# A change to a kernel

A Trainium2 kernel in raw Bass. Each change is traced through the code before it is run; then its result is given, and at the end why.

## The inputs

From the reference program:

~~~python
kernel_name = 'mk_decoder_postln_d2_seqx_r8_b56b14'
~~~

The reference program's inputs, by name, type and shape:

~~~text
x: float32 [4, 512, 128]
ctx_1024: float32 [4, 77, 128]
mask_BxSxS2_bf0: bool [4, 512, 77]
mask_Bx1xSxS2_ik1: int32 [4, 1, 512, 77]
L0_attn_in_proj_weight: float32 [384, 128]
L0_attn_in_proj_bias: float32 [384]
L0_attn_rel_pos_keys: float32 [33, 128]
L0_attn_out_w: float32 [128, 128]
L0_attn_out_b: float32 [128]
L0_xattn_Wq: float32 [128, 128]
L0_xattn_Wk: float32 [128, 128]
L0_xattn_Wv: float32 [128, 128]
L0_xattn_Wo: float32 [128, 128]
L0_ffn_ln_g: float32 [128]
L0_ffn_ln_b: float32 [128]
L0_ffn_bn_g: float32 [128]
L0_ffn_bn_b: float32 [128]
L0_ffn_bn_mean: float32 [128]
L0_ffn_bn_var: float32 [128]
L0_ffn_Wr: float32 [128, 8]
L0_ffn_br: float32 [8]
L0_ffn_W_down: float32 [8, 128, 64]
L0_ffn_b_down: float32 [8, 64]
L0_ffn_W_up: float32 [8, 64, 128]
L0_ffn_b_up: float32 [8, 128]
L1_attn_Wq: float32 [128, 128]
L1_attn_bq: float32 [128]
L1_attn_Wk: float32 [128, 128]
L1_attn_bk: float32 [128]
L1_attn_Wv: float32 [128, 128]
L1_attn_bv: float32 [128]
L1_attn_Wproj: float32 [16, 128]
L1_attn_log_bandwidth: float32 [16]
L1_xattn_WQ_w: float32 [128, 128]
L1_xattn_WQ_b: float32 [128]
L1_xattn_WK_w: float32 [128, 128]
L1_xattn_WK_b: float32 [128]
L1_xattn_WV_w: float32 [128, 128]
L1_xattn_WV_b: float32 [128]
L1_xattn_WO_w: float32 [128, 128]
L1_xattn_WO_b: float32 [128]
L1_ffn_ln1_w: float32 [2, 128]
L1_ffn_ln1_b: float32 [2, 128]
L1_ffn_ln2_w: float32 [2, 128]
L1_ffn_ln2_b: float32 [2, 128]
L1_ffn_wq: float32 [2, 128, 128]
L1_ffn_wk: float32 [2, 128, 128]
L1_ffn_wv: float32 [2, 128, 128]
L1_ffn_wo: float32 [2, 128, 128]
L1_ffn_bq: float32 [2, 128]
L1_ffn_bk: float32 [2, 128]
L1_ffn_bv: float32 [2, 128]
L1_ffn_bo: float32 [2, 128]
L1_ffn_gate_w: float32 [2, 128, 8]
L1_ffn_gate_b: float32 [2, 8]
L1_ffn_e_w1: float32 [2, 8, 128, 512]
L1_ffn_e_b1: float32 [2, 8, 512]
L1_ffn_e_w2: float32 [2, 8, 512, 128]
L1_ffn_e_b2: float32 [2, 8, 128]
~~~

## The kernel

This version passes the check below. Parts that the changes do not touch are left out, as marked.

~~~python
from contextlib import ExitStack
import numpy as np
import concourse.bass as bass
from concourse import mybir
F32 = mybir.dt.float32
BF16 = mybir.dt.bfloat16
I32 = mybir.dt.int32
U8 = mybir.dt.uint8
ALU = mybir.AluOpType
ACT = mybir.ActivationFunctionType
AX = mybir.AxisListType.X
B, S, D = 4, 512, 128
H, HD = 16, 8
T = S // 128
K2 = 77
E = 8
DFF = 512
# ... lines 18 to 24 left out
GROUP = 4
G = H // GROUP
PAIRS = G // 2
VW = 32
OW = HD + 1
# ... lines 30 to 32 left out
MAX_ROWS = 61
# ... lines 34 to 39 left out
WA = ["a_q", "a_k", "a_v", "a_o"]
# ... lines 41 to 61 left out
    at = step - KEY_FROM - 15
# ... lines 63 to 65 left out
    for step in range(SELF_STEPS):
# ... lines 67 to 79 left out
    at = step - CROSS_EXP[j] - 6
# ... lines 81 to 85 left out
    for step in range(CROSS_STEPS):
# ... lines 87 to 96 left out
_LN = {"stats": 1, "rstd": 1, "ln": T}
# ... lines 98 to 105 left out
COUNTS = {
# ... lines 107 to 109 left out
    "W": {},
    "X0": {**_CROSS, "turned": 3, "ctx_loaded": 16, "cxt": 1, "mstacked": 16 * G},
# ... lines 112 to 119 stand in the diff
    "M1": {**_MOE, "stats": 2, "rstd": 2, "ln": 2 * T, "zb": 1, "pick": 2, "picked0": 16, "picked1": 16, "up": 2 * NB,
           "hid": 2 * NB, "down": 3, "acc": 3, "res": 1, "stored": 16},
}
ROUND = ["X0", "F0", "BU", "X1", "S0", "M0", "S1", "M1"]
LANES = 2
ORDER = {
    "SP":
    "2fa516bc1ff006fe01ac5fc06a67fe422f01ff801fe01ac5fc06a648",
    "PE":
    "9455c0fcd8fffffe3c207039e07fc7ff9ff0fffce4400000000042eb6fdaf6cc333e4d502402dfffebffe0920496cbdad657"
    "6bbaffffffe4d08000000040000a8ed5ffff800d6b773d576b73a8eb4d15b2db5acd87dadb67dc1cfe84d040000208880556"
    "faaaaaaaaaaaaaab555552aab55404a81d5ffffe00a9addaeab6da7cc8faaa56d6d96b361fedb35b7703fa13410000080400"
    "03dbfaaa0360ffbf7bf7ffffe3ffc3fe07ffe1c8100000202000000113aeefdd7db3e435409001ff36dff5fff424c24cb55c"
    "bdbf97fdffff96900000225000000000ff6b7ff80155776baadb69f323eaa95b5b65acd87fb6cd6ddc0fe84d040000208880"
    "556faaaaaaaa555555555555555555502541d5ffffe00aab5daeab6da7cc8faaa56d6d96b361fedb376e703fa13410000080"
    "40003dbfaaa8000",
    "ACT":
    "c33336ffe001fe0f7dfbf8f9000002eb7aeaaaa906ffc7000fc76cdbfdfc8000407fffe00001fffc07dad932aeba6badfcf8"
    "400200c1ee90d5aaaaaaaa817fffe00001fff80fd6aaaab6bab5d5fcf840020005ed807ffcf800fffffffc100080800b6df5"
    "eaa9037fe078007fc755ff7f4012ffff800000001fff80fd6aaaab6bab5d5fcf8400200c1ee90d555555555415ffff00001f"
    "ff80fd6aaaab6bab5d9fcf840020005edc00",
    "POOL":
    "81fc72729f98547ffff800007fff800ffe333338cf33cfffc006000007fffe00007fff800ff8f333398f3cf3ffc00400001f"
    "8c63707f21c1ffffe00001fffe003fe3cccce63cf3cfff001800001ffff80001fffe003fe3cccce63cf3cfff0010000060",
    "DVE":
    "257096a955f47ffd9483fffffc00000007fad4a69ab8d4aa952f57ded57e505c66d8d99fffe0612190000ba07caffffa012a"
    "9555552b4a0007f21c8aaf7c1caffffe804aa52aaaa5aa8001fe807f361ffdf57fffff802828c000007e686955b96a92a5d2"
    "febdb93fe30c33366ffff061219206000605df95fff002aa52aaaa5aa8001fc8722abde872bffffa024a94aaaa96aa0007fa"
    "01fe00",
}
def weave(streams, order):
    for s in streams:
        next(s)
    for n in f"{int('1' + order, 16):b}"[1:]:
# ... lines 154 to 157 left out
class Lane:
    def __init__(self, nc, ctx, u, sb, psum):
# ... lines 160 to 164 left out
        for kind, _ in self.stages:
            self.base.append(dict(total))
# ... lines 167 to 172 stand in the diff
        self.qs32 = sb(f"qs{u}", [128, 2048])
        self.qs = self.qs32[:].bitcast(BF16).rearrange("p (h n) -> p h n", h=H // 2)
        self.ks32 = low
        self.ks = low.bitcast(BF16).rearrange("p (h n) -> p h n", h=H)
        self.spare = low
        self.bumps = self.high[:, 2048:4096].rearrange("p (t h n) -> p t h n", t=T, h=H)
        self.probs = self.high.rearrange("p (r n) -> p r n", r=SLOTS)
        self.dist = [arena[:, n * 2048:(n + 1) * 2048].rearrange("p (t n) -> p t n", t=T) for n in range(3)]
        self.hb = self.high.rearrange("p (e c n) -> p e c n", e=2, c=NB)
        self.chosen = low[:, 0:2 * CHOSEN].rearrange("p (e n) -> p e n", e=2)
        self.osb = region
# ... lines 184 to 186 left out
        self.res = flat[:, 1536:2048]
        self.x5 = sb(f"x5_{u}", [128, T, 128])
        self.nrm = sb(f"nrm{u}", [128, T, 128])
        self.ft = sb(f"ft{u}", [128, S])
        self.q32 = sb(f"q32_{u}", [128, S])
        self.k32 = sb(f"k32_{u}", [128, S])
# ... lines 193 to 201 stand in the diff
        self.cks = self.ckeys[:, 0:H * K2].rearrange("p (h n) -> p h n", h=H)
        self.cvalues = sb(f"cvalues{u}", [K2, VALUES])
# ... lines 204 to 221 left out
        self.rstd = sb(f"rstd{u}", [128, T])
        self.rmax = sb(f"rmax{u}", [128, T, H])
# ... lines 224 to 232 stand in the diff
        self.lm = flat[:, 832:872].rearrange("p (n t) -> p n t", n=10)
        self.wds = flat[:, 0:HH]
# ... lines 235 to 247 left out
    def sem(self, name):
        if name not in self.sems:
            self.sems[name] = self.ctx.enter_context(self.nc.semaphore(f"l{self.u}_{name}"))
        return self.sems[name]
class First:
    def __init__(self, b, banks, prod, x5, nrm, ft, q32, k32, a_v, rest):
        self.b, self.banks, self.ft, self.q32, self.k32 = b, banks, ft, q32, k32
        self.prod, self.x5, self.nrm, self.a_v = (m.rearrange("p (t n) -> p t n", t=T) for m in (prod, x5, nrm, a_v))
# ... lines 256 to 260 left out
class Place:
    def __init__(self, lane, n):
        self.lane, (self.kind, self.b) = lane, lane.stages[n]
        self.base = lane.base[n]
    def at(self, name, n):
        return self.lane.sem(name), self.base.get(name, 0) + n
    def last(self, name):
        return self.at(name, COUNTS[self.kind][name])
def build(nc, A, out):
    with ExitStack() as ctx:
        def sb(name, shape, dt=F32):
            return ctx.enter_context(nc.sbuf_tensor(f"sb_{name}", shape, dt))
        named = {}
        def sem(name):
            if name not in named:
                named[name] = ctx.enter_context(nc.semaphore(name))
            return named[name]
        psum = ctx.enter_context(nc.psum_tensor("banks", [128, 8, 512], F32))
        w = sb("w", [128, len(W), 128])
        cols = sb("cols", [128, len(C)])
# ... lines 281 to 291 stand in the diff
        ident = sb("ident", [128, 128])
        identb = sb("identb", [128, 128], BF16)
# ... lines 294 to 303 stand in the diff
        wup = sb("wup", [HH + 1, E, 128])
# ... lines 305 to 308 left out
        half = sb("half", [128, T])
# ... lines 310 to 312 left out
        lanes = [Lane(nc, ctx, u, sb, psum) for u in range(LANES)]
# ... lines 314 to 319 stand in the diff
                self.engine, self.sem, self.n = engine, sem(name), 0
# ... lines 321 to 324 left out
        def col(name):
            return cols[:, C[name]:C[name] + 1]
# ... lines 327 to 341 left out
        def norm_vector(dve, L, p, src, dst, n=0, after=None):
# ... lines 343 to 348 left out
        def moments(L, src, of=None):
# ... lines 350 to 361 left out
        def norm_pool(pool, L, p, n=0):
# ... lines 363 to 372 left out
        def project_tokens(dst, feat, weights, n=128):
            for t in range(T):
                i = nc.tensor.matmul(dst[:, t * n:(t + 1) * n], feat[:, t * 128:(t + 1) * 128], weights,
                                     start=True, stop=True)
            return i
# ... lines 378 to 426 left out
        def split_max(pool, L, p, g):
            negmax, res = (b[:, :, g * GROUP:(g + 1) * GROUP].rearrange("p t (s f) -> p t f s", f=2)
                           for b in (L.negmax, L.mres))
            part = L.mparts[:, g % 2]
# ... lines 431 to 445 left out
        def max_rows(act, L, p, src, g):
            act.wait_ge(*p.at("mturned", g + 1))
            if g >= 2:
                if p.kind == "X1":
# ... lines 450 to 462 stand in the diff
            return p.at({"max": "maxed", "turn": "mrows", "key": "probs"}[what], n + 1)
# ... lines 464 to 470 left out
        def finish_tensor(pe, L, p, acc, ring, wo):
            yield
            for pair in range(2):
                for two in range(PAIRS):
                    if pair or two:
                        yield
                    pe.wait_ge(*p.at("osb", two + 1))
# ... lines 478 to 482 left out
                i.then_inc(L.sem("spread"), 1)
# ... lines 484 to 487 left out
            i.then_inc(L.sem("turned"), 1)
# ... lines 489 to 494 left out
            nc.scalar.activation(L.ft[:], ring[2], ACT.Copy).then_inc(L.sem("ft"), 1)
# ... lines 496 to 520 left out
                turn(f.banks[0], f.x5).then_inc(L.sem("turned"), 1)
# ... lines 522 to 566 left out
                nc.scalar.activation(f.ft, f.banks[0], ACT.Copy).then_inc(L.sem("ft"), 1)
# ... lines 568 to 587 left out
                nc.scalar.activation(f.ft, f.banks[1], ACT.Copy).then_inc(L.sem("ft"), 1)
# ... lines 589 to 598 left out
        def first_vector(dve, L, p):
# ... lines 600 to 615 left out
                    .then_inc(L.sem("values"), 1)
# ... lines 617 to 629 left out
            for t in range(T):
                yield
                if t == 0:
                    dve.wait_ge(*p.last("values"))
                for f in L.firsts:
                    nc.vector.tensor_tensor(f.prod[:, t, :].rearrange("p (a d) -> p a d", d=HD),
                                            f.a_v.rearrange("p s (h d) -> p (s h) d", d=HD),
                                            f.sm[:, t, :, :].rearrange("p s h -> p (s h)").unsqueeze(2)
                                            .to_broadcast([128, 4 * H, HD]), ALU.mult).then_inc(L.sem("att"), 1)
            for n, f in enumerate(L.firsts):
# ... lines 640 to 642 left out
                nc.vector.tensor_tensor(f.x5, tok(f.banks[0]), f.nrm, ALU.add).then_inc(L.sem("res"), 1)
                yield
                dve.wait_ge(*p.at("res", n + 1))
# ... lines 646 to 651 left out
        def fuse_tensor(pe, L, p):
            b0, b1_, b2_, b3 = L.banks
# ... lines 654 to 679 stand in the diff
            dve_chain(nc.vector.tensor_scalar(bw[:, 1, :], bw[:, 0, :], -1.0, None, ALU.mult))
            nc.vector.tensor_tensor(bw[:, 1, :], bw[:, 1, :], bw[:, 0, :], ALU.min).then_inc(sem("w_negabs"), 1)
# ... lines 682 to 686 left out
            dve_chain(nc.vector.scalar_tensor_tensor(out=bw[:, 4, :], in0=bw[:, 0, :], scalar=0.0,
                                                     in1=bw[:, 3, :], op0=ALU.max, op1=ALU.add))
# ... lines 689 to 700 stand in the diff
            nc.scalar.activation(bw[:, 2, :], bw[:, 1, :], ACT.Exp).then_inc(sem("w_exp"), 1)
            act.wait_ge(sem("w_exp"), 1)
            nc.scalar.activation(bw[:, 3, :], bw[:, 2, :], ACT.Ln, bias=1.0).then_inc(sem("w_ln"), 1)
# ... lines 704 to 742 left out
        def cross_tensor(pe, L, p):
            j = int(p.kind == "X1")
            b0, b1_, b2_, b3 = L.banks
# ... lines 746 to 749 left out
                pe.wait_ge(sem("w_done"), 1)
# ... lines 751 to 755 left out
            turn(b0, xall[:, p.b]).then_inc(L.sem("turned"), 1)
# ... lines 757 to 759 left out
                nc.tensor.transpose(b3[:, 0:K2], L.cx[:], ident[0:K2, 0:K2]).then_inc(L.sem("turned"), 1)
# ... lines 761 to 767 left out
            nc.tensor.matmul(b1_, weight(f"x{j}_q"), L.ft[:], start=True, stop=True).then_inc(L.sem("q"), 1)
# ... lines 769 to 790 left out
            def less_maximum(h):
                if h % GROUP == 0:
# ... lines 793 to 799 stand in the diff
                pe.wait_ge(*p.at("probs", GROUP * (g + 1)))
                if g and g % 2 == 0:
                    pe.wait_ge(*p.at("osb", g // 2))
# ... lines 803 to 806 left out
                last.then_inc(L.sem("pv"), 1)
            yield
            pe.wait_ge(*p.at("k32", 1))
            pe.wait_ge(*p.at("q32", 1))
            pe.wait_ge(*p.at("values", 1))
            pe.wait_ge(*p.at("masks", 1))
            pe.wait_ge(*p.last("cleared"))
            pe.wait_ge(*p.last("k_first"))
            pe.wait_ge(*p.last("q_first"))
            for step in range(CROSS_STEPS):
                yield
                if step == T:
                    pe.wait_ge(*p.last("q_rest"))
                if step < G * T:
                    max_bank(step)
# ... lines 822 to 840 left out
        def cross_scalar(act, L, p):
            j = int(p.kind == "X1")
            b0, b1_, b2_, b3 = L.banks
# ... lines 844 to 848 left out
                nc.scalar.activation(L.ft[:], b0, ACT.Copy).then_inc(L.sem("ft"), 1)
# ... lines 850 to 854 left out
                nc.scalar.activation(L.ck32, b2_[:, 0:K2], ACT.Copy).then_inc(L.sem("k32"), 1)
            else:
                act.wait_ge(*p.at("turned", 1))
                nc.scalar.activation(L.ft[:], b0, ACT.Copy).then_inc(L.sem("ft"), 1)
                yield
                act.wait_ge(*p.at("k", 1))
                nc.scalar.activation(L.ck32, b2_[:, 0:K2], ACT.Identity, bias=col("x1_k"))\
                    .then_inc(L.sem("k32"), 1)
            yield
            act.wait_ge(*p.at("q", 1))
            nc.scalar.activation(L.q32[:], b1_, ACT.Identity, bias=(sc[:, 0:1] if j else 0.0), scale=SCALE)\
                .then_inc(L.sem("q32"), 1)
            for step in range(CROSS_STEPS):
# ... lines 868 to 873 left out
                if 0 <= h < H:
                    act.wait_ge(*p.at("key", h + 1))
                    if h >= SLOTS:
                        act.wait_ge(*p.at("pv", (h - SLOTS) // GROUP + 1))
# ... lines 878 to 880 left out
                if g is not None and g % 2:
                    yield
                    act.wait_ge(*p.at("pv", g + 1))
                    nc.scalar.activation(L.osb[:, g // 2, :], acc, ACT.Copy).then_inc(L.sem("osb"), 1)
            yield from finish_scalar(act, L, p, ring)
        def cross_pool(pool, L, p):
            j = int(p.kind == "X1")
            yield
            settled(pool, L, p)
            if j:
                yield
                pool.wait_ge(*p.at("k32", 1))
                yield from split_pool(pool, L, p, "k", L.ckpart, L.ckres, L.ck32)
            yield
            pool.wait_ge(*p.at("mask_loaded", 32))
            if j == 0:
                nc.gpsimd.tensor_scalar(L.cbias[:], L.mask0, -BIG, None, ALU.mult)
                nc.gpsimd.tensor_scalar(L.cbiast, L.mask0t, -BIG, None, ALU.mult).then_inc(L.sem("masks"), 1)
# ... lines 899 to 904 left out
            if j == 0:
                yield
                pool.wait_ge(*p.at("k32", 1))
# ... lines 908 to 913 left out
            if j:
                yield
                nc.gpsimd.memset(L.ks32, 0.0).then_inc(L.sem("filled"), 1)
            yield from norm_pool(pool, L, p)
        def cross_vector(dve, L, p):
            j = int(p.kind == "X1")
            b0, b1_, b2_, b3 = L.banks
# ... lines 921 to 924 left out
            dst = L.cvalues[:, OW:(H + 1) * OW].rearrange("p (h c) -> p h c", c=OW)[:, :, 0:HD]
            src = b3[0:K2, 0:128].rearrange("p (h d) -> p h d", d=HD)
            if j:
                nc.vector.tensor_tensor(dst, src, rows[0:K2, R["x1_v"], :].rearrange("p (h d) -> p h d", d=HD), ALU.add)\
                    .then_inc(L.sem("values"), 1)
            else:
                nc.vector.tensor_copy(dst, src).then_inc(L.sem("values"), 1)
# ... lines 932 to 973 left out
            nc.vector.tensor_tensor(x, tok(acc), L.nrm[:] if j else x, ALU.add).then_inc(L.sem("res"), 1)
            yield from norm_vector(dve, L, p, x, x, after=p.at("res", 1))
        def ffn_tensor(pe, L, p):
            b0, b1_, b2_, b3 = L.banks
            yield
            pe.wait_ge(*p.at("ln", T))
            turn(b0, L.nrm).then_inc(L.sem("turned"), 1)
# ... lines 981 to 993 left out
        def ffn_scalar(act, L, p):
            b0, b1_, b2_, b3 = L.banks
# ... lines 996 to 998 left out
                                 accum_out=L.zsum[:, 0:1]).then_inc(L.sem("ft"), 1)
# ... lines 1000 to 1009 left out
            nc.gpsimd.memset(L.x5[:], 1.0).then_inc(L.sem("filled"), 1)
            yield from norm_pool(pool, L, p)
            yield from norm_pool(pool, L, p, 1)
        def ffn_vector(dve, L, p):
            b0, b1_, b2_, b3 = L.banks
# ... lines 1015 to 1023 left out
            nc.vector.tensor_copy(L.zb, zs[:, 3:4].to_broadcast([128, 128])).then_inc(L.sem("zb"), 1)
# ... lines 1025 to 1054 left out
            nc.vector.tensor_tensor(x, tok(b3), x, ALU.add).then_inc(L.sem("res"), 1)
            yield from norm_vector(dve, L, p, x, x, 1, p.at("res", 1))
        def bump_tensor(pe, L, p):
            b0, b1_, b2_, b3 = L.banks
            yield
            settled(pe, L, p)
# ... lines 1061 to 1075 stand in the diff
                    pe.wait_ge(*p.at("osb", g - 1))
                pe.wait_ge(*p.at("hat", h + 1))
                for kb in range(T):
# ... lines 1079 to 1096 stand in the diff
            yield
            for g in range(G):
                if g:
                    yield
                pe.wait_ge(*p.at("osb", g + 1))
# ... lines 1102 to 1106 left out
        def bump_scalar(act, L, p):
            b0, b1_, b2_, b3 = L.banks
            yield
            act.wait_ge(*p.at("turned", 1))
# ... lines 1111 to 1130 stand in the diff
            yield
            keep(G - 1)
# ... lines 1133 to 1161 stand in the diff
                    tok(b1_).rearrange("p t (g j d) -> p t g j d", j=GROUP, d=HD)[:, :, :, j, :],
                    rows[:, R["b_v"], :].rearrange("p (g j d) -> p g j d", j=GROUP, d=HD)[:, :, j, :].unsqueeze(1)
                    .to_broadcast([128, T, G, HD]), ALU.add)
# ... lines 1165 to 1171 stand in the diff
            dve.wait_ge(*p.at("y", 1))
            nc.vector.tensor_tensor(x, tok(b2_), x, ALU.add).then_inc(L.sem("res"), 1)
            yield from norm_vector(dve, L, p, x, x, after=p.at("res", 1))
        def self_sync(sp, L, p):
            yield
            if p.kind == "S0":
                settled(sp, L, p)
                sp.wait_ge(L.sem("filled"), p.base["filled"])
                sp.dma_start(edge_rows(L.ks32), A["edges"]).then_inc(L.sem("k_edged"), 16)
            else:
                sp.wait_ge(L.sem("res"), p.base["res"])
# ... lines 1183 to 1196 left out
        def self_tensor(pe, L, p):
# ... lines 1198 to 1201 left out
            turn(acc, L.nrm).then_inc(L.sem("turned"), 1)
# ... lines 1203 to 1230 left out
            def weighted_values(g, v):
                tiles, n_units = SETS[v]
                pe.wait_ge(*p.at("cut", (NK * g + n_units) // 2))
                if g and g % 2 == 0 and v == 0:
                    pe.wait_ge(*p.at("osb", g // 2))
# ... lines 1236 to 1242 left out
                last.then_inc(L.sem("pv"), 1)
            yield
            pe.wait_ge(*p.at("values", 1))
            if l == 0:
                pe.wait_ge(*p.last("k_edged"))
            pe.wait_ge(*p.last("cleared"))
            pe.wait_ge(*p.last("q_first"))
            pe.wait_ge(*p.last("k_first"))
            for step in range(SELF_STEPS):
                yield
                if step == NM:
                    pe.wait_ge(*p.last("q_rest"))
                    pe.wait_ge(*p.last("k_rest"))
                if step < G * NM:
                    max_bank(step)
# ... lines 1258 to 1268 left out
        def self_scalar(act, L, p):
# ... lines 1270 to 1272 left out
            act.wait_ge(*p.at("turned", 1))
            nc.scalar.activation(L.ft[:], acc, ACT.Identity, bias=col(f"s{l}_b"), scale=col(f"s{l}_g"))\
                .then_inc(L.sem("ft"), 1)
            yield
            act.wait_ge(*p.at("q", 1))
            nc.scalar.activation(L.q32[:], ring[0], ACT.Identity, bias=sc[:, 1 + l:2 + l], scale=SCALE)\
                .then_inc(L.sem("q32"), 1)
            yield
            act.wait_ge(*p.at("k", 1))
            nc.scalar.activation(L.k32[:], ring[1], ACT.Identity, bias=col(f"s{l}_k")).then_inc(L.sem("k32"), 1)
# ... lines 1283 to 1300 left out
                    nc.scalar.activation(L.osb[:, g // 2, :], acc, ACT.Copy).then_inc(L.sem("osb"), 1)
# ... lines 1302 to 1323 left out
                i.then_inc(L.sem("cut"), 1)
# ... lines 1325 to 1333 left out
        def self_vector(dve, L, p):
# ... lines 1335 to 1344 left out
            dst = L.values[:, :, OW:(H + 1) * OW].rearrange("p t (h c) -> p t h c", c=OW)[:, :, :, 0:HD]
            nc.vector.tensor_tensor(dst, tok(ring[2]).rearrange("p t (h d) -> p t h d", d=HD),
                                    rows[:, R[f"s{l}_v"], :].rearrange("p (h d) -> p h d", d=HD).unsqueeze(1)
                                    .to_broadcast([128, T, H, HD]), ALU.add).then_inc(L.sem("values"), 1)
# ... lines 1349 to 1370 left out
            nc.vector.tensor_tensor(x, tok(acc), x, ALU.add).then_inc(L.sem("res"), 1)
# ... lines 1372 to 1390 left out
            turn(downs[0], L.nrm).then_inc(L.sem("turned"), 1)
# ... lines 1392 to 1437 left out
                    i.then_inc(L.sem("turned"), 1)
# ... lines 1439 to 1444 left out
        def moe_scalar(act, L, p):
# ... lines 1446 to 1451 left out
                                     accum_out=L.zsum[:, 0:1]).then_inc(L.sem("ft"), 1)
            else:
                nc.scalar.activation(L.ft[:], downs[0], ACT.Identity, bias=col("m0_b"), scale=col("m0_g"))\
                    .then_inc(L.sem("ft"), 1)
# ... lines 1456 to 1461 left out
            for e in range(2 if l else E):
                for c in range(NB):
# ... lines 1464 to 1468 left out
                    nc.scalar.activation(L.hb[:, e % 2, c, :], ups[k % 2], ACT.Gelu,
                                         bias=L.chosen[:, e, 2 * DFF + c:2 * DFF + c + 1] if l else b1[:, e, c:c + 1])\
# ... lines 1471 to 1479 left out
        def moe_vector(dve, L, p):
# ... lines 1481 to 1484 left out
            yield from norm_vector(dve, L, p, x, L.nrm, after=(L.sem("res"), p.base["res"]))
# ... lines 1486 to 1489 left out
                nc.vector.tensor_copy(L.zb, L.zsum[:, 1:2].to_broadcast([128, 128])).then_inc(L.sem("zb"), 1)
# ... lines 1491 to 1529 left out
            dve.wait_ge(*p.at("turned", 2))
# ... lines 1531 to 1534 left out
            nc.vector.tensor_tensor(x, tok(downs[1]), x, ALU.add).then_inc(L.sem("acc"), 1)
# ... lines 1536 to 1538 left out
            if l:
                yield
                dve.wait_ge(*p.last("acc"))
                nc.vector.tensor_tensor(x, x, L.x5[:], ALU.add).then_inc(L.sem("res"), 1)
# ... lines 1543 to 1550 stand in the diff
        n_loads, n_late, n_experts = 16 * len(loads), 16 * len(late), 16 * len(experts)
        dve_chain, pool_chain = Chain(nc.vector, "dve_chain"), Chain(nc.gpsimd, "pool_chain")
        with nc.Block() as block:
            @block.sync
            def _(sp):
# ... lines 1556 to 1558 left out
                for dst, src in late:
                    sp.dma_start(dst, src).then_inc(sem("late"), 16)
# ... lines 1561 to 1563 left out
                for lane in lanes:
                    sp.dma_start(edge_rows(lane.cks32[:, 0:H * K2 // 2]), A["cedges"]).then_inc(sem("edges"), 16)
                for dst, src in experts:
                    sp.dma_start(dst, src).then_inc(sem("experts"), 16)
                all_lanes({"A": nothing, "W": nothing, "X0": cross_sync, "F0": nothing, "BU": nothing,
                           "X1": cross_sync, "S0": self_sync, "M0": moe_sync, "S1": self_sync, "M1": moe_sync}, sp, ORDER["SP"])
                for lane in lanes:
                    sp.wait_ge(lane.sem("stored"), 16 * B // LANES)
# ... lines 1572 to 1575 left out
                all_lanes({"A": first_tensor, "W": fuse_tensor, "X0": cross_tensor, "F0": ffn_tensor, "BU": bump_tensor,
                           "X1": cross_tensor, "S0": self_tensor, "M0": moe_tensor, "S1": self_tensor,
                           "M1": moe_tensor}, pe, ORDER["PE"])
            @block.scalar
            def _(act):
                for dst, src in loads:
                    act.dma_start(dst, src).then_inc(sem("loaded"), 16)
# ... lines 1583 to 1587 left out
            def _(pool):
# ... lines 1589 to 1594 stand in the diff
                pool.wait_ge(sem("loaded"), n_loads)
                pool_chain(nc.gpsimd.tensor_scalar(bnr[:, 0:1], col("bn_var"), EPS, None, ALU.add))
                nc.gpsimd.tensor_tensor(bnr[:, 1:2], bnr[:, 0:1], half[:, 0:1], ALU.pow).then_inc(sem("w_pool"), 1)
# ... lines 1598 to 1608 left out
def lay_out(i):
    def t(a):
        return np.ascontiguousarray(np.transpose(a))
    def split3(a):
        return [t(a[n * D:(n + 1) * D]) for n in range(3)]
    def pair(name):
# ... lines 1615 to 1631 left out
    rows = [i["L1_attn_bv"], i["L1_xattn_WV_b"], i["L1_xattn_WO_b"]]
    for l in range(2):
        rows += [i["L1_ffn_bv"][l], i["L1_ffn_bo"][l]]
    gates = [i["L0_ffn_Wr"], *pair("gate_w")]
    gate_rows = [i["L0_ffn_br"], *pair("gate_b")]
# ... lines 1637 to 1646 stand in the diff
    for r in range(2):
        for j in range(GROUP):
            gather[j * VW + (1 - r) * OW:j * VW + (2 - r) * OW, r, j] = np.eye(OW)
    def all_parts(a, n):
        return np.broadcast_to(np.concatenate(a).reshape(1, n), (128, n))
    def edges(n):
        return np.repeat(np.eye(2, dtype=np.uint32) * 0x3F803F80, 3, 0).repeat(H // 2 * n // 2, 1).view(np.float32)
# ... lines 1654 to 1657 left out
    out = {
        "x": i["x"], "ctx": i["ctx_1024"], "mask0": m0, "mask0t": np.transpose(m0, (0, 2, 1)),
        "mask1": m1, "mask1t": np.transpose(m1, (0, 2, 1)),
        "wa": np.stack(wa, 1), "w": np.stack(w, 1), "cols": np.stack(cols, 1),
# ... lines 1662 to 1675 stand in the diff
        "w1": w1[0], "w2": w2[0], "b1": b1[0],
        "chosen": np.concatenate([w1[1], w2[1].reshape(128, E, DFF), b1[1]], axis=2),
# ... lines 1678 to 1680 left out
def kernel(**inputs):
# ... lines 1682 to 1689 left out
    res = run_bass_kernel_spmd(nc, [arrays], core_ids=[0])
    return res.results[0]["out_0"]
~~~

## The check

Each version is built for the chip and then run in the instruction-level simulator with its race detector on. The run must end, and the outputs must be finite and agree with the reference within bounds. A version can fail by a data race, a semaphore race, a deadlock, NaN or inf, wrong values, a read of memory that it has not written, or a refusal by the build. The simulator fills memory that was never written with NaN and refuses most reads of bytes that still belong to an earlier tile.

## Change 1, to the kernel above

~~~diff
--- before.py
+++ after.py
@@ -112,8 +112,8 @@
     "X1": {**_CROSS, "filled": 1, "raw": H, "masked": H, "xb": 1},
     "F0": {"stats": 2, "rstd": 2, "ln": 2 * T, "turned": 1, "ft": 1, "zb": 1, "logits": 1, "gap": 1, "probs": 1,
            "down_picked": 1, "down": 1, "hid": 1, "filled": 1, "up_picked": 1, "y": 1, "res": 1},
-    "BU": {**_LN, "turned": 1, "ft": 1, "k": 1, "k32": 1, "q": 1, "q32": 1, "q_split": 1, "v": 1, "values": 1,
-           "filled": 1, "spread": H, "dist": H, "hat": H, "pv": H, "osb": G, "y": 1, "res": 1},
+    "BU": {**_LN, "turned": 1, "ft": 1, "q": 1, "q32": 1, "q_split": 1, "zrows": 2 * G, "v": 1, "values": 1,
+           "filled": 1, "diff": 2 * H, "dist": 2 * H, "hat": H, "pv": H, "osb": G, "y": 1, "res": 1},
     "S0": {**_SELF, "k_edged": EDGES, "x5": 1},
     "M0": {**_MOE, "up": E * NB, "hid": E * NB, "down": E + 1, "acc": E + 1},
     "S1": _SELF,
@@ -167,6 +167,7 @@
             for name, n in COUNTS[kind].items():
                 total[name] = total.get(name, 0) + n
         self.banks = [psum[:, 4 * u + n, :] for n in range(4)]
+        self.pair = psum[:, 4 * u + 2:4 * u + 4, :]
         arena = sb(f"arena{u}", [128, 8192])
         region = sb(f"region{u}", [128, T, S])
         low, self.high = arena[:, 0:4096], arena[:, 4096:8192]
@@ -193,9 +194,11 @@
         self.att = self.q32[:].rearrange("p (t n) -> p t n", t=T)
         self.values = sb(f"values{u}", [128, T, VALUES])
         self.hid = self.x5[:].rearrange("p t n -> p (t n)")[0:HH + 1, :]
-        self.zpart = self.k32[0:96, 0:256].bitcast(BF16)
-        self.zmid = self.k32[0:H, 256:512].bitcast(BF16)
-        self.zres = self.nrm[:].rearrange("p t n -> p (t n)")[0:H, :]
+        self.zpart = self.k32[:, 0:256].bitcast(BF16)
+        self.zmid = self.k32[:, 256:512].bitcast(BF16)
+        self.zres = self.nrm[:].rearrange("p t n -> p (t n)")
+        zrows = self.qs32[:].bitcast(BF16).rearrange("p (s g n) -> p s g n", s=2, g=GROUP)
+        self.zquery, self.zkey = zrows[:, 0], zrows[:, 1]
         self.cwt = self.k32[0:E, :].rearrange("p (t n) -> p t n", t=T)
         self.cks32 = sb(f"cks{u}", [128, (H * K2 + 128 - K2 + 1) // 2])
         self.ckeys = self.cks32[:].bitcast(BF16)
@@ -224,9 +227,8 @@
         self.negmax = sb(f"negmax{u}", [128, T, H])
         self.mres = sb(f"mres{u}", [128, T, H])
         self.mparts = sb(f"mparts{u}", [128, 2, T, 2, 3, GROUP // 2], BF16)
-        self.mrows = sb(f"mrows{u}", [3 * GROUP, 2, S], BF16)
+        self.mrows = sb(f"mrows{u}", [128, 2, S], BF16)
         self.sums = sb(f"sums{u}", [128, T, H])
-        self.zk = sb(f"zk{u}", [128, T, H])
         self.zsum = sb(f"zsum{u}", [128, 4])
         self.zb = flat[:, 896:1024]
         self.lg = flat[:, 512:832].rearrange("p (n t e) -> p n t e", n=10, t=T)
@@ -281,11 +283,10 @@
         rows = sb("rows", [128, len(R), 128])
         gates = sb("gates", [128, 3, E])
         gate_rows = sb("gate_rows", [128, 3, E])
-        wproj = sb("wproj", [128, H])
         bw = sb("bw", [128, 6, H + G])
-        wz = sb("wz", [128, 2, H])
-        zkbias = sb("zkbias", [128, H])
-        zqbias = sb("zqbias", [H, 1])
+        wz = sb("wz", [128, 128])
+        zbias = sb("zbias", [128, 1])
+        zmask = sb("zmask", [128, 2, GROUP, 2])
         fold = sb("fold", [128, VW])
         gather = sb("gather", [128, 2, GROUP, OW])
         relcol = sb("relcol", [128, 7])
@@ -294,10 +295,8 @@
         blk = sb("blk", [128, H])
         rel = sb("rel", [128, 7, H])
         trib = sb("trib", [128, 128], BF16)
-        sel = sb("sel", [96, H])
-        selb = sb("selb", [96, H], BF16)
-        msel = sb("msel", [3 * GROUP, GROUP])
-        mselb = sb("mselb", [3 * GROUP, GROUP], BF16)
+        msel = sb("msel", [128, GROUP])
+        mselb = sb("mselb", [128, GROUP], BF16)
         rev = sb("rev", [128, E])
         wdown = sb("wdown", [128, E, HH])
         bdown = sb("bdown", [HH, E])
@@ -314,6 +313,7 @@
         spare = lanes[0].spare
         wa = spare[:, 0:len(WA) * 128].rearrange("p (i n) -> p i n", n=128)
         ra = spare[:, len(WA) * 128:(len(WA) + 2) * 128].rearrange("p (i n) -> p i n", n=128)
+        wproj = spare[:, (len(WA) + 2) * 128:(len(WA) + 4) * 128].rearrange("p (i n) -> p i n", n=128)
         tri = lanes[1].spare[:, 0:128]
         class Chain:
             def __init__(self, engine, name):
@@ -450,13 +450,13 @@
                     act.wait_ge(*p.at("key", GROUP * (g - 1)))
                 else:
                     act.wait_ge(*p.at("mstacked", 16 * (g - 1)))
-            nc.scalar.activation(L.mrows[:, g % 2, :], src[0:3 * GROUP, :], ACT.Copy).then_inc(L.sem("mrows"), 1)
+            nc.scalar.activation(L.mrows[0:3 * GROUP, g % 2, :], src[0:3 * GROUP, :], ACT.Copy).then_inc(L.sem("mrows"), 1)
         def stack_max(sp, L, p, g):
             sp.wait_ge(*p.at("mrows", g + 1))
             if g:
                 sp.wait_ge(*p.at("mstacked", 16 * g))
             n = GROUP // 2
-            sp.dma_start(L.qs[MAX_ROWS:MAX_ROWS + 6, g * n:(g + 1) * n, :], L.mrows[:, g % 2, :])\
+            sp.dma_start(L.qs[MAX_ROWS:MAX_ROWS + 6, g * n:(g + 1) * n, :], L.mrows[0:3 * GROUP, g % 2, :])\
                 .then_inc(L.sem("mstacked"), 16)
         def bank_free(p, unit):
             what, n = unit
@@ -654,26 +654,24 @@
             yield
             settled(pe, L, p)
             pe.wait_ge(sem("late"), n_late)
-            for n, name in enumerate(("b_k", "b_q")):
+            for n, name in enumerate(("b_q", "b_k")):
                 i = nc.tensor.transpose(b0[:, n * 128:(n + 1) * 128], weight(name), ident[:])
             i.then_inc(sem("w_turned"), 1)
-            nc.tensor.matmul(b1_[0:H, 0:1], wproj[:], col("b_q"), start=True, stop=True).then_inc(sem("w_qbias"), 1)
-            yield
-            pe.wait_ge(sem("w_spread"), 1)
-            nc.tensor.matmul(b2_[:, 0:H], L.zb, wproj[:], start=True, stop=True).then_inc(sem("w_kbias"), 1)
+            for n, name in enumerate(("b_q", "b_k")):
+                i = nc.tensor.matmul(b1_[:, 0:1], wproj[:, n, :], col(name), start=(n == 0), stop=(n == 1))
+            i.then_inc(sem("w_bias"), 1)
+            yield
             pe.wait_ge(sem("w_ready"), 1)
             for n in range(2):
-                i = nc.tensor.matmul(b3[:, n * H:(n + 1) * H], L.ft[:, n * 128:(n + 1) * 128], wproj[:],
-                                     start=True, stop=True)
+                i = nc.tensor.matmul(b3[:, 0:128], L.ft[:, n * 128:(n + 1) * 128], wproj[:, n, :],
+                                     start=(n == 0), stop=(n == 1))
             i.then_inc(sem("w_product"), 1)
         def fuse_vector(dve, L, p):
             b0, b1_, b2_, b3 = L.banks
             yield
             dve.wait_ge(sem("late"), n_late)
-            nc.vector.tensor_copy(L.zb, col("b_k").to_broadcast([128, 128])).then_inc(sem("w_spread"), 1)
             nc.vector.tensor_copy(identb[:], ident[:])
             nc.vector.tensor_copy(trib[:], tri)
-            nc.vector.tensor_copy(selb[:], sel[:])
             nc.vector.tensor_copy(mselb[:], msel[:])
             for n, name in enumerate(["x1_q", "s0_q", "s1_q"]):
                 nc.vector.tensor_scalar(sc[:, n:n + 1], col(name), SCALE, None, ALU.mult)
@@ -689,12 +687,10 @@
             dve_chain(nc.vector.tensor_scalar(bw[:, 1, :], bw[:, 4, :], 1e-4, None, ALU.add))
             dve_chain(nc.vector.reciprocal(bw[:, 2, :], bw[:, 1, :]))
             nc.vector.tensor_scalar(bw[:, 5, :], bw[:, 2, :], -1.0 / S, None, ALU.mult)
-            dve.wait_ge(sem("w_qbias"), 1)
-            nc.vector.tensor_copy(zqbias[:], b1_[0:H, 0:1])
-            dve.wait_ge(sem("w_kbias"), 1)
-            nc.vector.tensor_copy(zkbias[:], b2_[:, 0:H])
+            dve.wait_ge(sem("w_bias"), 1)
+            nc.vector.tensor_copy(zbias[:], b1_[:, 0:1])
             dve.wait_ge(sem("w_product"), 1)
-            nc.vector.tensor_copy(wz[:], b3[:, 0:2 * H].rearrange("p (n h) -> p n h", n=2)).then_inc(sem("w_done"), 1)
+            nc.vector.tensor_copy(wz[:], b3[:, 0:128]).then_inc(sem("w_done"), 1)
         def fuse_scalar(act, L, p):
             yield
             act.wait_ge(sem("w_negabs"), 1)
@@ -793,7 +789,7 @@
                     pe.wait_ge(*p.at("mrows", h // GROUP + 1))
                 pe.wait_ge(*p.at("masked", h + 1))
                 nc.tensor.matmul(bank_of(order, ring, ("key", h)),
-                                 mselb[:, h % GROUP:h % GROUP + 1].to_broadcast([3 * GROUP, 128]),
+                                 mselb[:, h % GROUP:h % GROUP + 1].to_broadcast([128, 128]),
                                  L.mrows[:, h // GROUP % 2, :], start=False, stop=True, skip_group_check=True)\
                     .then_inc(L.sem("key"), 1)
             def weighted_values(g):
@@ -1061,15 +1057,20 @@
             turn(b0, xall[:, p.b]).then_inc(L.sem("turned"), 1)
             yield
             pe.wait_ge(*p.at("ft", 1))
-            nc.tensor.matmul(b2_[0:H, :], wz[:, 1, :], L.ft[:], start=True, stop=True).then_inc(L.sem("q"), 1)
-            project_tokens(b3, L.ft, wz[:, 0, :], H).then_inc(L.sem("k"), 1)
+            nc.tensor.matmul(b2_, wz[:], L.ft[:], start=True, stop=True).then_inc(L.sem("q"), 1)
             yield
             project_tokens(b1_, L.ft, weight("b_v")).then_inc(L.sem("v"), 1)
-            def spread(h):
-                if h >= 2:
-                    pe.wait_ge(*p.at("dist", h - 1))
-                nc.tensor.matmul((b2_, b3)[h % 2], selb[:, h:h + 1].to_broadcast([96, 128]), L.zpart,
-                                 start=True, stop=True).then_inc(L.sem("spread"), 1)
+            def differences(h, half):
+                g, j = h // GROUP, h % GROUP
+                if half == 0 and (g == 0 or j == 0):
+                    pe.wait_ge(*p.at("zrows", GROUP + 1 + g if g else j + 2))
+                if h or half:
+                    pe.wait_ge(*p.at("dist", 2 * h + half))
+                for n in range(2):
+                    kb = 2 * half + n
+                    i = nc.tensor.matmul((b2_, b3)[n], L.zkey[:, j, kb * 128:(kb + 1) * 128], L.zquery[:, g, :],
+                                         start=True, stop=True)
+                i.then_inc(L.sem("diff"), 1)
             def weighted_values(h):
                 g = h // GROUP
                 if g >= 2 and h % GROUP == 0:
@@ -1079,18 +1080,14 @@
                     i = nc.tensor.matmul((b0, b1_)[g % 2][kb * VW:(kb + 1) * VW, :], L.bumps[:, kb, h, :],
                                          L.dist[h % 3][:, kb, :], start=(h % GROUP == 0), stop=(h % GROUP == GROUP - 1))
                 i.then_inc(L.sem("pv"), 1)
-            yield
-            pe.wait_ge(*p.at("q_split", 1))
-            pe.wait_ge(*p.at("k32", 1))
-            pe.wait_ge(*p.at("values", 1))
-            spread(0)
-            spread(1)
             for h in range(H):
-                yield
-                if h + 2 < H:
-                    spread(h + 2)
+                for half in range(2):
+                    yield
+                    differences(h, half)
                 if h:
                     yield
+                    if h == 1:
+                        pe.wait_ge(*p.at("values", 1))
                     weighted_values(h - 1)
             yield
             weighted_values(H - 1)
@@ -1111,20 +1108,19 @@
             nc.scalar.activation(L.ft[:], b0, ACT.Copy).then_inc(L.sem("ft"), 1)
             yield
             act.wait_ge(*p.at("q", 1))
-            nc.scalar.activation(L.q32[0:H, :], b2_[0:H, :], ACT.Identity, bias=zqbias[:, 0:1]).then_inc(L.sem("q32"), 1)
+            nc.scalar.activation(L.q32[:], b2_, ACT.Identity, bias=zbias[:, 0:1]).then_inc(L.sem("q32"), 1)
             def keep(g):
                 act.wait_ge(*p.at("pv", GROUP * (g + 1)))
                 nc.scalar.activation(L.osb[:, g, :], (b0, b1_)[g % 2], ACT.Copy, scale=bw[:, 5, H + g:H + g + 1])\
                     .then_inc(L.sem("osb"), 1)
             for h in range(H):
-                yield
-                act.wait_ge(*p.at("spread", h + 1))
-                if h >= 3:
-                    act.wait_ge(*p.at("pv", h - 2))
-                for kb in range(T):
-                    i = nc.scalar.activation(L.dist[h % 3][:, kb, :], (b2_, b3)[h % 2], ACT.Abs,
-                                             bias=L.zk[:, kb, h:h + 1])
-                i.then_inc(L.sem("dist"), 1)
+                for half in range(2):
+                    yield
+                    act.wait_ge(*p.at("diff", 2 * h + half + 1))
+                    if h >= 3 and half == 0:
+                        act.wait_ge(*p.at("pv", h - 2))
+                    nc.scalar.activation(L.dist[h % 3][:, 2 * half:2 * half + 2, :], L.pair, ACT.Abs)\
+                        .then_inc(L.sem("dist"), 1)
                 if h % GROUP == 2 and h > GROUP:
                     yield
                     keep(h // GROUP - 1)
@@ -1133,29 +1129,35 @@
         def bump_pool(pool, L, p):
             yield
             settled(pool, L, p)
-            nc.gpsimd.memset(L.zpart, 0.0)
             nc.gpsimd.memset(L.bumps, 0.0).then_inc(L.sem("filled"), 1)
             yield from norm_pool(pool, L, p)
         def bump_vector(dve, L, p):
             b0, b1_, b2_, b3 = L.banks
             x = xall[:, p.b]
             yield
-            dve.wait_ge(*p.at("k", 1))
-            nc.vector.scalar_tensor_tensor(
-                out=L.zk[:], in0=b3[:, 0:T * H].rearrange("p (t h) -> p t h", t=T), scalar=-1.0,
-                in1=zkbias[:].unsqueeze(1).to_broadcast([128, T, H]), op0=ALU.mult, op1=ALU.subtract)\
-                .then_inc(L.sem("k32"), 1)
-            yield
             dve.wait_ge(*p.at("q32", 1))
+            dve_chain(nc.vector.tensor_copy(L.zpart, L.q32[:]))
+            dve_chain(nc.vector.tensor_tensor(L.zres, L.q32[:], L.zpart, ALU.subtract))
+            dve_chain(nc.vector.tensor_copy(L.zmid, L.zres))
+            nc.vector.tensor_copy(L.zpart[32:64, :], L.zmid[32:64, :])
+            nc.vector.tensor_tensor(L.zpart[64:96, :], L.zres[64:96, :], L.zmid[64:96, :], ALU.subtract)\
+                .then_inc(L.sem("q_split"), 1)
+            def z_rows(dst, side, n):
+                nc.vector.tensor_scalar(dst[:, n, :], L.zpart, zmask[:, side, n, 0:1], zmask[:, side, n, 1:2],
+                                        ALU.mult, ALU.add).then_inc(L.sem("zrows"), 1)
+            yield
+            dve.wait_ge(*p.at("q_split", 1))
+            z_rows(L.zquery, 0, 0)
+            z_rows(L.zkey, 1, 0)
+            yield
+            for j in range(1, GROUP):
+                z_rows(L.zkey, 1, j)
+            yield
+            for g in range(1, G):
+                z_rows(L.zquery, 0, g)
+            yield
+            dve.wait_ge(*p.at("v", 1))
             dve.wait_ge(*p.at("filled", 1))
-            m = L.q32[0:H, :]
-            dve_chain(nc.vector.tensor_copy(L.zpart[0:H, :], m))
-            dve_chain(nc.vector.tensor_tensor(L.zres, m, L.zpart[0:H, :], ALU.subtract))
-            dve_chain(nc.vector.tensor_copy(L.zmid, L.zres))
-            nc.vector.tensor_copy(L.zpart[32:32 + H, :], L.zres)
-            nc.vector.tensor_tensor(L.zpart[64:64 + H, :], L.zres, L.zmid, ALU.subtract).then_inc(L.sem("q_split"), 1)
-            yield
-            dve.wait_ge(*p.at("v", 1))
             for j in range(GROUP):
                 i = nc.vector.tensor_tensor(
                     L.bumps[:, :, j::GROUP, j * HD:(j + 1) * HD],
@@ -1165,7 +1167,7 @@
             i.then_inc(L.sem("values"), 1)
             for h in range(H):
                 yield
-                dve.wait_ge(*p.at("dist", h + 1))
+                dve.wait_ge(*p.at("dist", 2 * (h + 1)))
                 nc.vector.tensor_scalar(L.dist[h % 3], L.dist[h % 3], bw[:, 1, h:h + 1], bw[:, 1, h:h + 1],
                                         ALU.min, ALU.subtract).then_inc(L.sem("hat"), 1)
             yield
@@ -1543,8 +1545,8 @@
                 yield from norm_vector(dve, L, p, x, x, 1, p.last("res"))
         loads = [(ident[:], A["ident"]), (wa, A["wa"]), (cols[:], A["cols"]), (blk[:], A["blk"]),
                  (relcol[:], A["relcol"]), (ra, A["ra"])]
-        late = [(w[:], A["w"]), (bw[:, 0, :], A["bw"]), (tri, A["tri"]), (sel[:], A["sel"]), (msel[:], A["msel"]),
-                (gather[:], A["gather"]), (wproj[:], A["wproj"]), (rows[:], A["rows"]), (gates[:], A["gates"]),
+        late = [(w[:], A["w"]), (bw[:, 0, :], A["bw"]), (tri, A["tri"]), (zmask[:], A["zmask"]), (msel[:], A["msel"]),
+                (gather[:], A["gather"]), (wproj, A["wproj"]), (rows[:], A["rows"]), (gates[:], A["gates"]),
                 (gate_rows[:], A["gate_rows"]), (rev[:], A["rev"]), (fold[:], A["fold"]), (wdown[:], A["wdown"]),
                 (bdown[:], A["bdown"]), (wup[:], A["wup"])]
         experts = [(b2[:], A["b2"]), (b1[:], A["b1"]), (w1[:], A["w1"]), (w2[:], A["w2"])]
@@ -1589,6 +1591,7 @@
                 pool_chain(nc.gpsimd.memset(half[:], -0.5))
                 for lane in lanes:
                     nc.gpsimd.memset(lane.cks32[:], 0.0)
+                    nc.gpsimd.memset(lane.mrows[:], 0.0)
                     nc.gpsimd.memset(lane.qs32[:], 0.0)
                     nc.gpsimd.memset(lane.values[:], 1.0)
                     pool_chain(nc.gpsimd.memset(lane.cvalues[:], 1.0))
@@ -1637,10 +1640,17 @@
     near = i["L0_attn_rel_pos_keys"][REL - 3:REL + 4, 0:HD]
     key, query = np.arange(128)[:, None], np.arange(128)[None, :]
     late = (-BIG * (key > query)).astype(np.float32)
-    sel = np.zeros((96, H), np.float32)
-    msel = np.zeros((3 * GROUP, GROUP), np.float32)
+    zmask = np.zeros((4, 2, G, GROUP, 2, GROUP, 2), np.float32)
+    for n in range(GROUP):
+        zmask[:3, 0, n, :, 0, n, 0] = 1
+        zmask[:3, 1, n, :, 0, n, 1] = 1
+        zmask[:3, 1, :, n, 1, n, 0] = -1
+        zmask[:3, 0, :, n, 1, n, 1] = 1
+    wproj = np.zeros((D, 2, 4, 2, H), np.float32)
+    for side in range(2):
+        wproj[:, side, :, side, :] = t(i["L1_attn_Wproj"])[:, None, :]
+    msel = np.zeros((128, GROUP), np.float32)
     for part in range(3):
-        sel[part * 32:part * 32 + H] = np.eye(H)
         for j in range(GROUP):
             msel[j % 2 * 3 * GROUP // 2 + part * GROUP // 2 + j // 2, j] = 1
     gather = np.zeros((128, 2, GROUP, OW), np.float32)
@@ -1662,14 +1672,14 @@
         "ra": all_parts(ra, 2 * 128).reshape(128, 2, 128),
         "rows": all_parts(rows, len(R) * 128).reshape(128, len(R), 128),
         "gates": np.stack(gates, 1), "gate_rows": all_parts(gate_rows, 3 * E).reshape(128, 3, E),
-        "wproj": t(i["L1_attn_Wproj"]), "bw": np.concatenate([all_parts([i["L1_attn_log_bandwidth"]], H),
+        "wproj": wproj.reshape(D, 2, 128), "bw": np.concatenate([all_parts([i["L1_attn_log_bandwidth"]], H),
                               np.tile(np.repeat(i["L1_attn_log_bandwidth"].reshape(G, GROUP), HD, axis=1).T,
                                       (T, 1))], 1),
         "fold": np.tile(np.eye(VW, dtype=np.float32), (T, 1)), "gather": gather,
         "noedges": np.zeros((6, 2048), np.float32), "edges": edges(S), "cedges": edges(K2),
         "relcol": np.tile(t(near), (H, 1)), "ident": np.eye(128, dtype=np.float32),
         "blk": np.repeat(np.eye(H, dtype=np.float32), HD, axis=0),
-        "tri": t(late), "sel": sel, "msel": msel,
+        "tri": t(late), "zmask": zmask.reshape(128, 2, GROUP, 2), "msel": msel,
         "rev": np.broadcast_to(np.arange(E, 0, -1).astype(np.float32), (128, E)),
         "wdown": np.transpose(i["L0_ffn_W_down"], (1, 0, 2)), "bdown": t(i["L0_ffn_b_down"]),
         "wup": np.transpose(np.concatenate([i["L0_ffn_W_up"], i["L0_ffn_b_up"][:, None]], 1), (1, 0, 2)),
~~~

### Trace

1. The diff, hunk by hunk.
 - `COUNTS["BU"]`: drops k, k32, spread; adds zrows 8 and diff 32; dist becomes 32.
 - `Lane`: `self.pair` covers banks 4u+2 and 4u+3. `zpart`, `zmid`, `zres` become 128 partitions. `zquery`, `zkey` are views of `qs32`. `mrows` has 128 partitions; `zk` goes.
 - Shared: `wproj` moves to lane 0's spare columns 768 to 1023; `wz`, `zbias`, `zmask` change; `sel` goes; `msel` has 128 rows.
 - Max path: `mrows[0:12]` is written and stacked; the matmul contracts over 128.
 - Stage W: fused product in b3, bias in b1.
 - Stage BU: PE `differences`, ACT `Abs` over two banks, DVE `z_rows`, other yield counts.
 - Loads, memset of `mrows`, host arrays.

2. Can `wproj` overlap wa or ra? wa has 4·128 = 512 columns and ra ends at 768. `wproj` takes (6)·128 to (8)·128 = 768 to 1023, two blocks, which matches [D, 2, 128]. PE waits for `late` before reading. Lane 0's BU writes dist at arena columns 0 to 2047, but X0 waits for `w_done` ahead of it. How stage A's `First` places its scratch is in left-out lines, so nothing follows there.

3. Does stage W compute the same quantities? b0 takes transposes of b_q then b_k. The product accumulates n=0 with start and n=1 with stop into b3[:, 0:128], and DVE copies it after `w_product`. The bias group in b1[:, 0:1] is likewise two matmuls, and `w_bias` follows the second. Each group has its own bank, so the Trainium skill's PSUM rule about two open groups sharing a bank × quadrant is not touched.

4. Are the masks right? Partition order is (part 4, side 2, g 4, j 4) = 128. Query g: side 0 rows of group g keep z; side 1 rows of group g become 1. Key j: side 1 rows of index j become −z; side 0 rows of index j become 1. The contraction gives zq(g,j) − zk(g,j), summed over parts 0 to 2. Part 3 has multiplier 0 and addend 0. The result is the same |q−k|.

5. Is the three-way split ordered? `zpart` gets the bf16 head on every row, chained; `zres` is chained; `zmid` is chained. Rows 32:64 then take mid and rows 64:96 take res − mid, with both inputs starting in the same quadrant. `z_rows` waits for q_split 1. The unfenced copy to rows 32:64 stands in the same place as the old one, earlier on the in-order engine than the incrementing instruction, whose completion is waited for.

6. Semaphore numbers. zrows: query0 = 1, key0 = 2, key1..3 = 3..5, query1..3 = 6..8. PE waits j+2 = 2..5 for g=0, and 4+1+g = 6, 7, 8 later. These match. diff: ACT waits 2h+half+1, from 1 to 32. PE waits dist 2h+half, so both banks are free again before each pair: h=0/half=1 waits 1; h=15/half=1 waits 31. DVE waits 2(h+1), 2 to 32. Slot reuse at h=3 waits pv 1, the reader of slot 0. Closed.

7. Banks: b2 is first read by ACT for q32, and the zrows wait covers that read before `differences` writes. b1 holds v until `values`, waited at h==1; b1 becomes an accumulator only at g=1. b0 was read by ft before. The ACT operand `L.pair` is [128, 2, 512] from PSUM to [128, 2, 512] in SBUF, a legal read.

8. Does the zero padding hold? `mrows` is cleared on Pool for all 128 partitions; only rows 0 to 11 are rewritten; `msel` is zero above row 11. Thus no NaN enters the K=128 contraction. `qs32` is now overwritten in BU with finite values on all rows. X1 rewrites its own rows, and waits `p.last("cleared")`. The sync code issuing that clear is left out, so whether it can precede BU's writes is undecided.

9. Space: wproj (64 bytes), zk (256) and others go; wz grows from 128 to 512 bytes, zmask adds 64. Growth is small.

10. The yields. `weave` advances two lane generators by bits of `ORDER`, and no `ORDER` string is altered. Count BU, PE main part: old one yield before the spreads, 16 plus 15 in the loop, 32; new 32 plus 15, 47: +15. ACT: old 16 in the loop, new 32: +16. DVE: old three ahead of the loop, new five: +2. Pool: 0. W on PE loses one.

11. Do these shifts matter? One bit is one yield of one lane. After a lane's first BU, PE is 15 and ACT 16 of that lane's steps behind the schedule that the string encoded, DVE 2, Pool 0. After the second the lags are 30 and 32. The lane still ahead of BU has no such lag. Thus on PE, more of lane B is issued before a given step s of lane A than on DVE.

12. Can this close a cycle? Within BU of lane A, PE needs DVE's `hat` for A each head, and ACT needs PE. Suppose DVE is placed at a lane A wait for step s of PE, ahead of a lane B instruction t. PE, having slipped, has B's successor of t ahead of A's step s. PE then waits for DVE's t, DVE for PE's s. Engines are in-order queues and have no way past a blocked wait. The strings have long alternating stretches such as `aaaaaaaa` and `55555555`, where slack is a step or two, far under 15.

13. Could the leftover steps be lost instead? The trailing zero bits show that exhausted generators are tolerated or leftover lines drain; those lines (154 to 157) are left out. Either outcome is unfavourable: undrained steps would leave waits without increments, such as `stored`, and drained ones run lane after lane late. The precise crossing cannot be hand-run with most yields unseen.

14. Weighing: the arithmetic, counts, banks and masks close. The remaining risks are the stale weave order, which points to instructions waiting on each other, and lesser ones in hidden lines: the `cleared` DMA beside `zquery` and the stage A use of the spare. The forecast is a hang, held with moderate confidence; if it passes, the riskiest new access is the `zrows` overwrite of `qs32`.

Verdict before the run: it deadlocks (chance of passing: 42 in 100).

### Result

The version deadlocked.

~~~text
DeadlockException: Deadlock detected!
simulate(): machine quiescent with 49 timeline(s) still parked — deadlock:
  core 0 I-10614: parked on SemWait { wait: SyncWait { sync_type: semaphore, id: 246, ant_name: Some("l1_stats"), wait_mode: sem_ge_imm, wait_value: Some(6), wait_reg: None }, receive_overhead_ns: 35 }
  core 0 I-12411: parked on SemWait { wait: SyncWait { sync_type: semaphore, id: 217, ant_name: Some("l1_dist"), wait_mode: sem_ge_imm, wait_value: Some(12), wait_reg: None }, receive_overhead_ns: 7 }
  core 0 I-1561: parked on SemWait { wait: SyncWait { sync_type: semaphore, id: 217, ant_name: Some("l1_dist"), wait_mode: sem_ge_imm, wait_value: Some(11), wait_reg: None }, receive_overhead_ns: 29 }
[cut]
~~~

## Trying a fix

Steps 10 to 12 found it. In lane 1's first `BU`, PE waits for `l1_dist` 11 before `differences(5, 1)` and DVE waits for 12 for head 5. ACT owes number 11, whose `diff` 11 and `pv` 3 PE has already issued, so ACT is likely held by lane 0.

~~~diff
--- before.py
+++ after.py
@@ -125,5 +125,5 @@
 ORDER = {
     "SP":
-    "2fa516bc1ff006fe01ac5fc06a67fe422f01ff801fe01ac5fc06a648",
+    "",
     "PE":
     "9455c0fcd8fffffe3c207039e07fc7ff9ff0fffce4400000000042eb6fdaf6cc333e4d502402dfffebffe0920496cbdad657"
@@ -148,8 +148,13 @@
     "01fe00",
 }
+READY = set()
 def weave(streams, order):
+    READY.clear()
     for s in streams:
         next(s)
     for n in f"{int('1' + order, 16):b}"[1:]:
+        if int(n) not in READY:
+            next(streams[int(n)], None)
+    for n in "0" * 4096 + "1" * 4096:
         next(streams[int(n)], None)
     for s in streams:
@@ -738,4 +743,6 @@
             sp.dma_start(L.mask0t, A["mask0t"][b]).then_inc(L.sem("mask_loaded"), 16)
         def cross_tensor(pe, L, p):
+            READY.add(L.u)
+            yield
             j = int(p.kind == "X1")
             b0, b1_, b2_, b3 = L.banks
@@ -836,4 +843,6 @@
             yield from finish_tensor(pe, L, p, acc, ring, f"x{j}_o")
         def cross_scalar(act, L, p):
+            READY.add(L.u)
+            yield
             j = int(p.kind == "X1")
             b0, b1_, b2_, b3 = L.banks
@@ -881,4 +890,6 @@
             yield from finish_scalar(act, L, p, ring)
         def cross_pool(pool, L, p):
+            READY.add(L.u)
+            yield
             j = int(p.kind == "X1")
             yield
@@ -913,4 +924,6 @@
             yield from norm_pool(pool, L, p)
         def cross_vector(dve, L, p):
+            READY.add(L.u)
+            yield
             j = int(p.kind == "X1")
             b0, b1_, b2_, b3 = L.banks
~~~

The strings order only stages A and W. Each lane then parks at its first cross stage, and every engine issues lane 0's remaining steps before lane 1's, so `BU` of one lane cannot wait behind the other. Overlap of the lanes is given up. The risks are the left-out body of `weave`, a hidden dependence of lane 0 on lane 1 after stage W, and a fault the hang hid, such as `zquery` beside the clear of `qs32`. Chance of passing: 66 in 100.

The patched version passed the check.

The pass confirms crossed lane orders as the fault; the patched version was not run on a chip. The patch cures it but adds more order than needed: past stage W each engine issues all of lane 0 before lane 1, giving up the recorded mix. "Each lane then parks" is false for SP, whose string is emptied. "Cannot wait behind the other" is false as well: lane 1's `BU` is queued behind all of lane 0. What is gone is the circle, since past stage W no step of lane 0 is queued behind a step of lane 1. The printed part of the message shows no wait of ACT and none of lane 0, so the step that held ACT is not shown; the pass bears out the lane order as a whole. The patch guessed at the left-out body of `weave`; no hunk was tested alone.

## Why change 1 failed

Each engine's queue is in order, so the queues' mixes of the two lanes must agree with one common order in which every increment comes before its wait. `ORDER` fixes each mix by counting yields, as the printed head of `weave` shows. Before the change the strings fitted the yields of `BU`, and the waits did not cross. With the new yields the same strings give other mixes.

The Trainium skill adds that ACT and DVE queues are strict FIFO and matmuls keep program order. So a chip would hang as well (not run).

The trace in hindsight. Steps 10 to 12 decided it: the recount gives PE 32 to 47, ACT 16 to 32, DVE 3 to 5, as written. Step 10's last item is false: "W on PE loses one". The diff removes the `yield` before the `w_spread` wait and adds one before the `w_ready` wait, so W keeps its count.

Step 2 is false in "writes dist at arena columns 0 to 2047": the three slots cover 0 to 6143; `wproj` at 768 to 1023 lies in slot 0. Step 9's "Growth is small" is false too: per partition the change adds 452 bytes (`wz` 384, `zmask` 64, `zbias` 4) and drops 740 (`zk` 256 in each of two lanes, `wproj` 64, `zkbias` 64, `zqbias` 4, `sel` 64, `selb` 32), so before padding the use shrinks.

Step 12's "slack is a step or two" was a guess, and steps 12 and 13 rested on left-out lines of `weave` and on unseen yields. The trace did not reach the lane or the head that the message gives, nor ACT, whose increments both printed `l1_dist` waits need; step 12 supposed PE and DVE waiting for each other.

The doubts in steps 2 and 8 (`wproj` in the spare, `zquery` beside `cleared`) are not borne out in the patched version, which touches neither and passes, though with its own order of the lanes. The drain question of step 13 stays open: the patch feeds 4096 steps per lane, so its pass does not show whether leftover steps are drained.

To carry over. When an edit adds or removes `yield` in generators that a hand-recorded order string interleaves, count the steps per engine before and after; if any count shifts and the strings stay the same, suspect crossed waits between in-order queues, most of all where the shifts are unequal.
